# A change to a kernel

A Trainium2 kernel in Tile. Each change is traced through the code before it is run; then its result is given, and at the end why.

## The inputs

From the reference program:

~~~python
kernel_name = 'mk_sandwich_d1_jaxref_r4_263028'
_drawn_inputs = setup_inputs
def setup_inputs(seed: int=0):
    np.random.seed(seed)
    _w = jnp.asarray
    def _L0_attn_setup():
        import jax, jax.numpy as jnp
        import numpy as np
        B, S, DM = (2, 512, 512)
        H, KVH, HD = (16, 4, 128)
        REP = H // KVH
        ROPE_BASE = 10000.0
        EPS = 1e-06
        def _rope_tables(seq_len, dim):
            inv_freq = 1.0 / ROPE_BASE ** (jnp.arange(0, dim, 2, dtype=jnp.float32) / dim)
            t = jnp.arange(seq_len, dtype=jnp.float32)
            freqs = jnp.outer(t, inv_freq)
            emb = jnp.concatenate([freqs, freqs], -1)
            return (jnp.cos(emb), jnp.sin(emb))
        def _rotate_half(x):
            d = x.shape[-1] // 2
            return jnp.concatenate([-x[..., d:], x[..., :d]], axis=-1)
        key = jax.random.key(seed)
        k0, k1, k2, k3, k4 = jax.random.split(key, 5)
        w = lambda k, o, i: jax.random.normal(k, (o, i), jnp.float32) * (1.0 / np.sqrt(i))
        return {'x': jax.random.normal(k0, (B, S, DM), jnp.float32), 'Wq': w(k1, H * HD, DM), 'Wk': w(k2, KVH * HD, DM), 'Wv': w(k3, KVH * HD, DM), 'Wo': w(k4, DM, H * HD)}
    _L0_attn_in = _L0_attn_setup()
    def _L0_ffn_setup():
        import jax, jax.numpy as jnp
        import numpy as np
        def _sparsify_2to4(h):
            B, S, I = h.shape
            g = h.reshape(B, S, I // 4, 4)
            a = jnp.abs(g)
            _, idx = jax.lax.top_k(a, 2)
            pos = jnp.arange(4)
            mask = (pos == idx[..., 0:1]) | (pos == idx[..., 1:2])
            return (g * mask.astype(g.dtype)).reshape(B, S, I)
        key = jax.random.key(seed)
        k1, k2, k3, k4 = jax.random.split(key, 4)
        B, S, H, I = (4, 512, 512, 2048)
        x = jax.random.normal(k1, (B, S, H), dtype=jnp.float32)
        w_gate = jax.random.normal(k2, (H, I), dtype=jnp.float32) / np.sqrt(H)
        w_up = jax.random.normal(k3, (H, I), dtype=jnp.float32) / np.sqrt(H)
        w_down = jax.random.normal(k4, (I, H), dtype=jnp.float32) / np.sqrt(I)
        return {'x': x, 'w_gate': w_gate, 'w_up': w_up, 'w_down': w_down}
    _L0_ffn_in = _L0_ffn_setup()
    _d = {'L0_attn_x': _L0_attn_in['x'], 'L0_attn_Wq': _L0_attn_in['Wq'], 'L0_attn_Wk': _L0_attn_in['Wk'], 'L0_attn_Wv': _L0_attn_in['Wv'], 'L0_attn_Wo': _L0_attn_in['Wo'], 'L0_ffn_w_gate': _L0_ffn_in['w_gate'], 'L0_ffn_w_up': _L0_ffn_in['w_up'], 'L0_ffn_w_down': _L0_ffn_in['w_down']}
    _x0 = _d['L0_attn_x']
    _d['L0_attn_x'] = jax.random.normal(jax.random.fold_in(jax.random.key(seed), 1), (2, 1024, 512), dtype=_x0.dtype)
    del _x0
    return _d
def setup_inputs(seed=0):
    import zlib
    import numpy as np
    out = dict(_drawn_inputs(seed))
    spreads = {}
    factors = {}
    for name, (base, spread) in spreads.items():
        noise = np.random.default_rng([zlib.crc32(name.encode()), seed]).standard_normal(out[name].shape)
        drawn = base * np.exp(spread * noise) if base else spread * noise
        out[name] = jnp.asarray(drawn.astype(out[name].dtype))
    for name, factor in factors.items():
        out[name] = (out[name] * factor).astype(out[name].dtype)
    return out
~~~

## The kernel

This version passes the check below. Parts that the changes do not touch are left out, as marked.

~~~python
from contextlib import ExitStack
from functools import partial
import concourse.bass as bass
import concourse.tile as tile
from concourse import mybir
from concourse._compat import with_exitstack
from concourse.masks import make_identity
F32 = mybir.dt.float32
BF16 = mybir.dt.bfloat16
AF = mybir.ActivationFunctionType
ALU = mybir.AluOpType
PSUM = bass.MemoryType.PSUM
P = 128
B, S, DM = 2, 1024, 512
H, KVH, HD = 16, 4, 128
REP = H // KVH
DFF = 2048
NIC = DM // P
NC = S // P
NT = B * NC
NJB = DFF // 512
NM = NT // 4
LN_EPS = 1e-5
DEN_EPS = 1e-6
FACTORS = {1: (0, 0), 2: (1, 1), 3: (4, 2), 4: (2, 6), 5: (6, 3), 6: (3, 4), 7: (5, 5)}
@with_exitstack
def kernel_body(
# ... lines 28 to 30 left out
    wq: bass.AP,
    wk: bass.AP,
    wv: bass.AP,
    wo: bass.AP,
    w_gate: bass.AP,
    w_up: bass.AP,
    w_down: bass.AP,
    rope: bass.AP,
    out: bass.AP,
):
    nc = tc.nc
    const = ctx.enter_context(tc.tile_pool(name="const", bufs=1))
    small = ctx.enter_context(tc.tile_pool(name="small", bufs=3))
    dram = ctx.enter_context(tc.tile_pool(name="dram", bufs=1, space=bass.MemoryType.DRAM))
    ident = const.tile([P, P], F32, name="ident")
    make_identity(nc, ident)
    causal = const.tile([P, P], F32, name="causal")
    nc.gpsimd.memset(causal, 1.0)
    nc.gpsimd.affine_select(
        out=causal,
        in_=causal,
        compare_op=ALU.is_ge,
        fill=0.0,
        base=0,
# ... lines 55 to 62 stand in the diff
    ]
    d_dram = dram.tile([P, 7, NJB, 512], F32, name="d_dram")
    wkv_dram = dram.tile([P, 7, 2, 256], F32, name="wkv_dram")
    wq_dram = dram.tile([P, 7, 2, 512], F32, name="wq_dram")
    wo_dram = dram.tile([P, 7, 4, 256], F32, name="wo_dram")
    xf_dram = [dram.tile([P, 7, 2, P], F32, name=f"xf{c}") for c in range(NC)]
    qb_dram, ob_dram = (
        [[dram.tile([P, 4 * P], F32, name=f"{of}{k}{i}") for i in range(4)] for k in range(2)]
        for of in ("qb", "ob")
    )
    y_dram = [dram.tile([P, B, DM], F32, name=f"y{c}") for c in range(NC)]
# ... lines 74 to 92 stand in the diff
            return t[:, 0 : shape[1] * shape[2]].rearrange("p (h d) -> p h d", d=shape[2])
        def keep(b, name):
            t = keeps.tile(shape, F32, tag="keep", name=name)
            nc.scalar.copy(t, b)
            return t
        b = bank("cb")
        product(b, 1, True)
        s1 = keep(b, "u1")
        yield
        a = bank("ca")
        product(a, 2, True)
        nc.vector.tensor_tensor(c11, s1, a, ALU.add)
        yield
# ... lines 106 to 123 stand in the diff
        while live:
            live = [r for r in live if next(r, live) is not live]
    pool = {}
    half = [P, 2, 256]
    def place(m, tt):
        return tt // 2, 2 * m + tt % 2
    def combinations(t, b11, b12, b21, b22, engine=None):
        nc.vector.tensor_tensor(t[:, 0], b12, b11, ALU.subtract)
        nc.vector.tensor_tensor(t[:, 1], b22, t[:, 0], ALU.subtract)
        nc.vector.tensor_tensor(t[:, 2], b21, t[:, 1], ALU.subtract)
        (engine or nc.gpsimd).tensor_tensor(b12, b22, b12, ALU.subtract)
        return [b11, b21, b22, t[:, 0], t[:, 1], b12, t[:, 2]]
    def load_x2(m):
        xts = []
        for c in range(2 * m, 2 * m + 2):
            t = pool["fx"].tile([P, B, DM], F32, tag="fx", name="fx")
            nc.sync.dma_start(out=t, in_=x2_dram[c])
            xts.append(t)
        return [xts[tt % 2][:, tt // 2, :] for tt in range(4)]
    def ffn_normalize(xts):
        xns = []
        for tt in range(4):
            mean, rs = layernorm_scale(xts[tt], "f")
            xn = pool["ln"].tile([P, NIC, P], F32, tag="ln", name="fxn")
            normalize(xn.rearrange("p c d -> p (c d)"), xts[tt], mean, rs)
            xns.append(xn)
        return xns
    def ffn_input(xns, psum, tag, engine=None):
        xnT = pool["xs"].tile([P, NIC, 4 * P], F32, tag="fxnT", name="fxnT")
        for tt in range(4):
            pt = psum.tile([P, NIC, P], F32, tag=tag, name="psx")
            for j in range(NIC):
                nc.tensor.transpose(pt[:, j, :], xns[tt][:, j, :], ident)
            nc.scalar.copy(xnT[:, :, tt * P : (tt + 1) * P], pt)
            yield
        t = pool["xs"].tile([P, 3, 2, 256], F32, tag="fxt", name="fxt")
        yield combinations(
            t,
            xnT[:, 0:2, 0:256],
            xnT[:, 0:2, 256:512],
            xnT[:, 2:4, 0:256],
            xnT[:, 2:4, 256:512],
            engine,
        )
    def load_gu(weights, i):
        w = pool["ring"].tile([P, 2, 2, P], F32, tag="gu", name="wgu")
        of = weights[:, FACTORS[i][0], :]
        nc.sync.dma_start(out=w.rearrange("p k j c -> p (k j c)"), in_=of)
        return w
    def project_ffn(load, xf):
        def product(bank, i, start):
            xi = FACTORS[i][1]
            w = load(i)
            for j in range(2):
                for k in range(2):
                    nc.tensor.matmul(
# ... lines 180 to 184 left out
                        skip_group_check=True,
                    )
        return product
    def gate(xf, jb, s, psum, load=None):
        def done(g21):
            nc.scalar.activation(s[:, 1::2, 0:256], g21, AF.Silu)
        yield from strassen(
            (psum, pool["keeps"]),
            half,
            project_ffn(load or partial(load_gu, gu_dram[jb][0]), xf),
            s[:, 0::2, 0:256],
            s[:, 0::2, 256:512],
            s[:, 1::2, 256:512],
            done,
        )
        nc.scalar.activation(s[:, 1::2, 256:512], s[:, 1::2, 256:512], AF.Silu)
        nc.scalar.activation(s[:, 0::2, :], s[:, 0::2, :], AF.Silu)
    def up(xf, jb, s, h, psum):
        def done(u21):
            nc.vector.tensor_tensor(h[:, 1::2, 0:256], s[:, 1::2, 0:256], u21, ALU.mult)
        yield from strassen(
# ... lines 206 to 211 left out
            done,
# ... lines 213 to 215 left out
    def hidden(xf, jb, s=None):
        h = pool["h"].tile([P, 4, 512], F32, tag="h", name="h")
        if s is None:
            s = new_s("s")
            together(gate(xf, jb, s, pool["ps"]), up(xf, jb, s, h, pool["ps"]))
        else:
            together(up(xf, jb, s, h, pool["ps"]))
# ... lines 223 to 230 left out
        nc.vector.tensor_tensor(
            g0, a[:, 0:1, :].broadcast_to([P, 3, 512]), a[:, 1:4, :], ALU.is_ge
        )
        g1 = pool["m"].tile([P, 2, 512], BF16, tag="g1", name="g1")
        nc.vector.tensor_tensor(
            g1, a[:, 1:2, :].broadcast_to([P, 2, 512]), a[:, 2:4, :], ALU.is_ge
# ... lines 237 to 240 left out
        nc.vector.tensor_tensor(n[:, 0, :], g0[:, 0, :], g0[:, 1, :], ALU.add)
        nc.vector.tensor_tensor(n[:, 0, :], n[:, 0, :], g0[:, 2, :], ALU.add)
        nc.vector.tensor_tensor(n[:, 1, :], g1[:, 0, :], g0[:, 0, :], ALU.subtract)
        nc.vector.tensor_tensor(n[:, 1, :], n[:, 1, :], g1[:, 1, :], ALU.add)
        nc.vector.tensor_tensor(n[:, 2, :], g2, g0[:, 1, :], ALU.subtract)
        nc.vector.tensor_tensor(n[:, 2, :], n[:, 2, :], g1[:, 0, :], ALU.subtract)
        nc.vector.tensor_tensor(n[:, 3, :], g2, g1[:, 1, :], ALU.add)
        nc.vector.tensor_tensor(n[:, 3, :], n[:, 3, :], g0[:, 2, :], ALU.add)
        kept = ((2.0, ALU.is_ge), (1.0, ALU.is_ge), (0.0, ALU.is_ge), (1.0, ALU.is_le))
        for r, (count, op) in enumerate(kept):
            nc.vector.scalar_tensor_tensor(
                h[:, r, :], n[:, r, :], count, h[:, r, :], op, ALU.mult
            )
        t = pool["h"].tile([P, 3, 2, 256], F32, tag="ht", name="ht")
# ... lines 255 to 276 stand in the diff
                (pool["ps"], pool["keeps"]),
                half,
                product,
                y[:, 0:2, 0:256],
# ... lines 281 to 295 stand in the diff
    rctx = ctx.enter_context(ExitStack())
    def left(name, bufs, **more):
        return actx.enter_context(
            tc.tile_pool(name=name, bufs=bufs, reuse_waits="tile", **more)
        )
    def right(name, bufs):
        return rctx.enter_context(
            tc.tile_pool(name=name, bufs=bufs, side="right", reuse_waits="tile")
        )
    wo_pool = left("a_wo", 1)
    xp = left("a_x", 2)
    kv = left("a_kv", 2)
    qp = left("a_q", 2)
    ap_ = left("a_o", 1)
    stp = left("a_state", 2)
    ps_mm = left("ps_mm", 4, space=PSUM)
    ps_tr = left("ps_tr", 1, space=PSUM)
# ... lines 313 to 316 left out
    ln = right("a_ln", 2)
    rawp = right("a_raw", 2)
    def load_x(c):
        t = xp.tile([P, B, DM], F32, tag="x", name="x")
        nc.sync.dma_start(out=t, in_=x[:, c * P : (c + 1) * P, :].rearrange("b p d -> p b d"))
        return t
    def rows(w, first, blocks, col, width):
        return w[first * P : (first + blocks) * P, col : col + width].rearrange(
            "(k p) o -> p k o", p=P
        )
    def kv_quarter(gp, i, k):
        return rows((wk, wv)[i], 2 * k, 2, gp * 256, 256)
    def q_quarter(gp, i, k):
        return rows(wq, 2 * k, 2, (2 * gp + i) * 512, 512)
    def o_quarter(gp, i, k):
        return rows(wo, (2 * gp + k) * 4, 4, i * 256, 256)
    def new_factors(name, blocks, width):
        return (wo_pool if name == "wo" else wp).tile([P, 7, blocks, width], F32, tag=name, name=name)
    def sums(t, engine):
# ... lines 336 to 343 stand in the diff
            yield
# ... lines 345 to 361 stand in the diff
        for to, of in src(q):
            nc.sync.dma_start(out=to, in_=of)
        return view(q), dst
    def prepare(units):
        loaded = prepare_load(*units[0])
        written = None
        yield
        for n in range(len(units)):
            (a11, a12, a21, a22), dst = loaded
            if written:
                written()
            for k, a in enumerate((a11, a12, a22)):
                nc.sync.dma_start(out=dst(k), in_=a)
            yield
            if n + 1 < len(units):
                loaded = prepare_load(*units[n + 1])
            nc.gpsimd.tensor_tensor(a22, a21, a22, ALU.add)
            nc.gpsimd.tensor_tensor(a21, a11, a21, ALU.subtract)
            yield
            nc.gpsimd.tensor_tensor(a11, a22, a11, ALU.subtract)
            nc.gpsimd.tensor_tensor(a12, a12, a11, ALU.subtract)
            def written(dst=dst, sums=(a11, a12, a21, a22)):
                for k, a in enumerate(sums):
                    nc.sync.dma_start(out=dst(3 + k), in_=a)
            yield
        written()
    def whole(of):
        return lambda q: [(q, of)]
    def quarters(quarter, part):
        def src(q):
            for n, (i, k) in enumerate(((0, 0), (0, 1), (1, 0), (1, 1))):
                of = quarter(1, i, k)[:, part]
                yield q[:, n, :].rearrange("p (k c) -> p k c", c=of.shape[2]), of
        return src
# ... lines 396 to 405 left out
    def into_d(jb):
# ... lines 407 to 411 left out
    def prepare_all():
        yield from sums(wo_sb, nc.gpsimd)
        units = []
        for quarter, t, parts in (
            (kv_quarter, wkv_dram, (slice(0, 2),)),
            (q_quarter, wq_dram, (slice(0, 1), slice(1, 2))),
            (o_quarter, wo_dram, (slice(0, 2), slice(2, 4))),
        ):
            for part in parts:
                units.append((quarters(quarter, part), view_quarters, part_of(t, part)))
        for jb in range(NJB):
            for i, w in enumerate((w_gate, w_up)):
                units.append((whole(columns(w, jb)), view_gu, into_gu(gu_dram[jb][i])))
        for jb in range(NJB):
            of = w_down[jb * 512 : (jb + 1) * 512, :].rearrange("(p r) o -> p r o", r=4)
            units.append((whole(of), view_d, into_d(jb)))
        yield from prepare(units)
    preparing = prepare_all()
    def transposed(src):
        t = ps_tr.tile([P, 4, P], F32, tag="tr", name="pst")
# ... lines 432 to 435 left out
        t = qp.tile([P, 4, REP, 32], F32, tag="blocks", name="blocks", bufs=4)
# ... lines 437 to 451 left out
    def by_block(t):
        return t.rearrange("p h (u t) -> p h u t", t=32)
    xf = {}
    def step_normalize(n):
        xns = []
        for b in range(B):
            mean, rs = layernorm_scale(xt[n][:, b, :], "a")
            normalize(xt[n][:, b, :], xt[n][:, b, :], mean, rs)
            xns.append(xt[n][:, b, :].rearrange("p (c d) -> p c d", c=NIC))
        return xns
    def step_input(n, xns, batches=range(B)):
        if 0 in batches:
            xf[n] = ln.tile([P, 7, 2, P], F32, tag="xf", name="xf")
        t = xf[n]
        for b in batches:
            pt = transposed(xns[b])
            if b == 0:
                nc.scalar.copy(t[:, 0:2].rearrange("p q k d -> p (q k) d"), pt)
            else:
                nc.vector.tensor_tensor(t[:, 3], pt[:, 0:2, :], t[:, 0], ALU.subtract)
                nc.scalar.copy(t[:, 2], pt[:, 2:4, :])
        if 1 in batches:
            nc.vector.tensor_tensor(t[:, 4], t[:, 2], t[:, 3], ALU.subtract)
            nc.vector.tensor_tensor(t[:, 5], t[:, 4], t[:, 0], ALU.subtract)
            nc.vector.tensor_tensor(t[:, 6], t[:, 1], t[:, 4], ALU.subtract)
            nc.sync.dma_start(out=xf_dram[n], in_=t)
    def step_input_again(n):
        t = ln.tile([P, 7, 2, P], F32, tag="xf", name="xf")
        nc.sync.dma_start(out=t, in_=xf_dram[n - NC])
        xf[n] = t
    def project(w, x_):
        def product(bank, i, start):
            wi, xi = FACTORS[i]
            for k in range(2):
                nc.tensor.matmul(
                    bank.rearrange("p h d -> p (h d)"),
                    x_[:, xi, k, :],
                    w[:, wi, k, :],
                    start=(start and k == 0),
                    stop=(k == 1),
                    skip_group_check=True,
                )
# ... lines 494 to 503 stand in the diff
            u.rearrange("p h (t d) -> p (h t) d", t=2),
            src.rearrange("p h (t d) -> p (h t) d", t=2),
            cos,
            ALU.mult,
        )
        nc.vector.tensor_tensor(
            r.rearrange("p h (t d) -> p h t d", t=2),
            src.rearrange("p h (t d) -> p h t d", t=2)[:, :, ::-1, :],
            sin,
            ALU.mult,
        )
        nc.gpsimd.tensor_tensor(u, u, r, ALU.add)
        nc.scalar.activation(r, u, AF.Relu, scale=-1.0)
        nc.scalar.activation(r, r, AF.Exp, scale=-1.0)
        nc.vector.scalar_tensor_tensor(dst, u, 0.0, r, ALU.max, ALU.add)
# ... lines 519 to 525 stand in the diff
        v1[n] = v
        yield from strassen_a(
            256,
            project(weights[n // NC][0], xf[n]),
            raw[:, 0:2, :],
            raw[:, 2:4, :],
            v[:, 2:4, 0:HD],
# ... lines 533 to 550 stand in the diff
            project(weights[n // NC][1], xf[n]),
            raw[0],
            raw[2],
            raw[1],
            lambda t: feature(2, t),
        )
        for i, _ in enumerate(run):
            if i == 1:
                feature(0, raw[0])
            elif i == 4:
                feature(1, raw[1])
            elif i == 6:
                feature(3, raw[2])
            yield
    state = {}
    qT, am, o, blocks, landed = {}, {}, {}, {}, {}
    def q_store(n, i):
        store_blocks(q_blocks.pop((n, i)), qb_dram[n % 2][i])
# ... lines 569 to 575 stand in the diff
        b, j = GROUPS[i]
        sc = ps_sc.tile([P, REP, P], F32, tag="sc", name="sc")
        nc.tensor.matmul(
            sc.rearrange("p h t -> p (h t)"),
            kT[n][:, 2 * b + j, :],
            qT[n, i].rearrange("p h t -> p (h t)"),
            start=True,
            stop=True,
        )
        t = qp.tile([P, REP, P], F32, tag="am", name="am")
        nc.vector.tensor_tensor(
            t, sc, causal.unsqueeze(1).broadcast_to([P, REP, P]), ALU.mult
        )
        am[n, i] = t
    def attend(n, i):
        b, j = GROUPS[i]
        c = n % NC
        v = v1[n][:, 2 * b + j, :]
        nm = ps_nm.tile([P, 2, 512], F32, tag="nm", name="nm")
        nmv = nm[:, :, 0 : 2 * (HD + 1)].rearrange("p i (j d) -> p i j d", j=2)
        q, a = qT.pop((n, i)), am.pop((n, i))
        for h in range(REP):
            dst = nmv[:, h // 2, h % 2, :]
            if c > 0:
                nc.tensor.matmul(dst, q[:, h, :], state[b, j], start=True, stop=False)
            nc.tensor.matmul(dst, a[:, h, :], v, start=(c == 0), stop=True)
        if c < NC - 1:
            ds = nm[:, 0, 2 * (HD + 1) : 3 * (HD + 1)]
            nc.tensor.matmul(ds, kf[n][:, 2 * b + j, :], v, start=True, stop=True)
        den = small.tile([P, 2, 2], F32, tag="den", name="den")
        nc.vector.tensor_scalar_add(den, nmv[:, :, :, HD], DEN_EPS)
        nc.vector.reciprocal(den, den)
        t = qp.tile([P, REP, HD], F32, tag="o", name="o", bufs=1)
        for h in range(REP):
            nc.scalar.activation(
                t[:, h, :],
                nmv[:, h // 2, h % 2, 0:HD],
# ... lines 613 to 615 left out
        if n + 1 < STEPS:
            blocks[n, i] = turned(t)
        else:
            o[n, i] = t
        if c < NC - 1:
            new = stp.tile([P, HD + 1], F32, tag=f"s{b}{j}", name="state")
            if c == 0:
                nc.scalar.copy(new, ds)
            else:
                nc.vector.tensor_tensor(new, ds, state[b, j], ALU.add)
# ... lines 626 to 632 stand in the diff
        of[n, place] = t
        return t
    def o_store(n, i):
        store_blocks(blocks.pop((n, i)), ob_dram[n % 2][i])
    def o_load(n, i):
        landed["o", n, i] = load_blocks(ob_dram[n % 2][i])
    def o_copy(n, i, t=None):
        t = landed.pop(("o", n, i)) if t is None else t
        if i < 3:
# ... lines 642 to 653 stand in the diff
        gp, c = n // NC, n % NC
        w = weights[gp][2]
        def product(bank, i, start):
            wi, xi = FACTORS[i]
            for k in range(4):
                nc.tensor.matmul(
                    bank.rearrange("p h d -> p (h d)"),
                    of[n, xi][:, k, :],
                    w[:, wi, k, :],
                    start=(start and k == 0),
                    stop=(k == 3),
                    skip_group_check=True,
                )
        y = ap_.tile([P, B, DM], F32, tag="y", name="y", bufs=2)
        if gp == 1:
            part = ap_.tile([P, B, DM], F32, tag="part", name="ypart")
            nc.sync.dma_start(out=part, in_=y_dram[c])
            xr = load_x(c)
        yield from strassen_a(
            256,
            product,
            heads(y[:, 0, 0:256]),
            heads(y[:, 1, 0:256]),
            heads(y[:, 1, 256:512]),
            lambda t: nc.scalar.copy(heads(y[:, 0, 256:512]), t),
        )
        if gp == 0:
            later.append(lambda: nc.sync.dma_start(out=y_dram[c], in_=y))
            return
        for b in range(B):
# ... lines 684 to 698 stand in the diff
    def finish(g):
# ... lines 700 to 706 stand in the diff
        xts = load_x2(0)
        loaded = [
            {i: load_gu(gu_dram[jb][0], i) for i in (1, 2, 6, 5, 7, 4, 3)} for jb in range(2)
        ]
        return xts, loaded, ffn_normalize(xts)
    with tc.manual_schedule(
        engines={mybir.EngineType.PE, mybir.EngineType.Pool, mybir.EngineType.SP}
# ... lines 714 to 870 stand in the diff
            tc.tile_pool(name=f"f_{name}", bufs=bufs, reuse_waits="tile", **more)
        )
    late("wd", 3)
    late("h", 4)
    late("m", 1)
    late("y", 1)
    late("ps", 8, space=PSUM)
    for m in range(NM):
        hf = [hidden(xf, jb, gates.pop(0) if gates else None) for jb in range(NJB)]
# ... lines 880 to 888 stand in the diff
    import numpy as _np
    import concourse.bacc as _bacc
    import concourse.tile as _tile
    from concourse import mybir as _mybir
    from concourse.bass_utils import run_bass_kernel_spmd as _run
    given = {name: _np.asarray(a) for name, a in inputs.items()}
    def grouped(w):
        return w.reshape(DM, NJB, P, 4).transpose(0, 1, 3, 2).reshape(DM, DFF)
    inv_freq = _np.float32(1.0) / _np.float32(10000.0) ** (
        _np.arange(0, HD, 2, dtype=_np.float32) / _np.float32(HD)
    )
    freqs = _np.outer(_np.arange(S, dtype=_np.float32), inv_freq)
    cos, sin = _np.cos(freqs), _np.sin(freqs)
    laid_out = {
        "x": given["L0_attn_x"],
        "wq": given["L0_attn_Wq"].T,
        "wk": given["L0_attn_Wk"].T,
        "wv": given["L0_attn_Wv"].T,
        "wo": given["L0_attn_Wo"].T,
# ... lines 908 to 910 left out
        "rope": _np.stack([cos, -sin, sin], axis=1),
# ... lines 912 to 914 left out
    for name, a in laid_out.items():
        a = _np.ascontiguousarray(a)
        arrays[f"in_{name}_dram"] = a
        args.append(
            nc.dram_tensor(
                f"in_{name}_dram", a.shape, _mybir.dt.from_np(a.dtype), kind="ExternalInput"
            ).ap()
        )
    args.append(
        nc.dram_tensor("out_0_dram", (B, S, DM), _mybir.dt.float32, kind="ExternalOutput").ap()
# ... lines 925 to 929 left out
~~~

## The check

Each version is built for the chip and then run in the instruction-level simulator with its race detector on. The run must end, and the outputs must be finite and agree with the reference within bounds. A version can fail by a data race, a semaphore race, a deadlock, NaN or inf, wrong values, a read of memory that it has not written, or a refusal by the build. The simulator fills memory that was never written with NaN and refuses most reads of bytes that still belong to an earlier tile. Tile gives a tile its slot at its first write; tiles of one tag take their slots in the order in which the code first writes them, while other ready work may be reordered; a deadlock over slots is found when the kernel is built. The race detector takes semaphore waits and drains, with what follows from them, as order. Queue order serves between TensorE's matmuls and transposes, except in the row-tile case below; on another engine it does not order a compute instruction's write after an earlier compute instruction's read, whatever the distance. It also counts as data races, when nothing orders them, two engines on one PSUM bank and 32-partition quadrant, reads included; two matmuls from different row tiles of one tiling mode into one bank and quadrant; and two Pool instructions in which different Q7 cores both read or both write the same 16 partitions, the cores being counted from each operand's start partition. A wait on an engine's compute instruction covers its earlier compute instructions. Most reads of SBUF or PSUM bytes last written under another tensor's name are refused, padding included.

## Change 1, to the kernel above

~~~diff
--- before.py
+++ after.py
@@ -55,8 +55,6 @@
         pattern=[[1, P]],
         channel_multiplier=-1,
     )
-    eps = const.tile([P, 1], F32, name="eps")
-    nc.gpsimd.memset(eps, LN_EPS)
     gu_dram = [
         [dram.tile([P, 7, 512], F32, name=f"gs{jb}"), dram.tile([P, 7, 512], F32, name=f"us{jb}")]
         for jb in range(NJB)
@@ -74,19 +72,23 @@
     x2_dram = [dram.tile([P, B, DM], F32, name=f"x2_{c}") for c in range(NC)]
     def columns(w, j):
         return w[:, j * 512 : (j + 1) * 512].rearrange("(c p) o -> p c o", p=P)
-    def layernorm_scale(src, tag):
-        st = small.tile([P, nc.vector.BN_STATS_DIM], F32, tag=f"st{tag}", name="st")
-        nc.vector.bn_stats(st, src)
+    def layernorm_stats(src, tag):
+        st = small.tile([P, 2, nc.vector.BN_STATS_DIM], F32, tag=f"st{tag}", name="st")
+        nc.vector.bn_stats(st[:, 0, :], src)
+        return st
+    def layernorm_scale(src, tag, st=None):
+        if st is None:
+            st = layernorm_stats(src, tag)[:, 0:1, :]
+        else:
+            nc.vector.bn_stats(st[:, 1, :], src)
         mv = small.tile([P, nc.vector.BN_AGGR_DIM], F32, tag=f"mv{tag}", name="mv")
         nc.vector.bn_aggr(mv, st)
-        sd = small.tile([P, 1], F32, tag=f"sd{tag}", name="sd")
-        nc.scalar.activation(sd, mv[:, 1:2], AF.Sqrt, bias=eps)
         rs = small.tile([P, 1], F32, tag=f"rs{tag}", name="rs")
-        nc.vector.reciprocal(rs, sd)
+        nc.vector.tensor_scalar(rs, mv[:, 1:2], LN_EPS, -0.5, ALU.add, ALU.pow)
         return mv[:, 0:1], rs
     def normalize(dst, src, mean, rs):
         nc.vector.tensor_scalar(dst, src, mean, rs, ALU.subtract, ALU.mult)
-    def strassen(pools, shape, product, c11, c12, c22, done):
+    def strassen(pools, shape, product, c11, c12, c22, done, split=False):
         psum, keeps = pools
         def bank(name):
             t = psum.tile([P, 512], F32, tag="mm", name=name)
@@ -106,18 +108,22 @@
         product(b, 6, False)
         s2 = keep(b, "u2")
         yield
-        e = bank("ce")
+        rows = range(shape[1]) if split else [slice(0, shape[1])]
+        es = [bank("ce")[:, r] for r in rows]
+        e = es if split else es[0]
         product(e, 5, True)
         yield
         product(b, 7, False)
         s3 = keep(b, "u3")
-        nc.vector.tensor_tensor(c22, s3, e, ALU.add)
+        for r, er in zip(rows, es):
+            nc.vector.tensor_tensor(c22[:, r], s3[:, r], er, ALU.add)
         yield
         product(b, 4, False)
         done(b)
         yield
         product(e, 3, False)
-        nc.vector.tensor_tensor(c12, s2, e, ALU.add)
+        for r, er in zip(rows, es):
+            nc.vector.tensor_tensor(c12[:, r], s2[:, r], er, ALU.add)
         yield
     def together(*runs):
         live = list(runs)
@@ -255,22 +261,25 @@
         return combinations(
             t, h[:, 0:2, 0:256], h[:, 0:2, 256:512], h[:, 2:4, 0:256], h[:, 2:4, 256:512]
         )
-    def down(hf):
+    def down(hf, last):
         def product(bank, i, start):
             wi, hi = FACTORS[i]
             w = pool["wd"].tile([P, NJB, 2, 256], F32, tag="wd", name="wd")
             nc.sync.dma_start(out=w.rearrange("p b k c -> p b (k c)"), in_=d_dram[:, wi])
-            for jb in range(NJB):
-                for j in range(2):
-                    for k in range(2):
-                        nc.tensor.matmul(
-                            bank[:, j, :],
-                            hf[jb][hi][:, k, j * P : (j + 1) * P],
-                            w[:, jb, k, :],
-                            start=(start and jb == 0 and j == 0 and k == 0),
-                            stop=(jb == NJB - 1 and j == 1 and k == 1),
-                            skip_group_check=True,
-                        )
+            split = isinstance(bank, list)
+            blocks = [(jb, j) for jb in range(NJB) for j in range(2)]
+            if split:
+                blocks.sort(key=lambda block: block[1])
+            for jb, j in blocks:
+                for k in range(2):
+                    nc.tensor.matmul(
+                        bank[j] if split else bank[:, j, :],
+                        hf[jb][hi][:, k, j * P : (j + 1) * P],
+                        w[:, jb, k, :],
+                        start=(start and jb == 0 and k == 0 and (split or j == 0)),
+                        stop=(jb == NJB - 1 and (split or j == 1) and k == 1),
+                        skip_group_check=True,
+                    )
         y = pool["y"].tile([P, 4, DM], F32, tag="y", name="y")
         together(
             strassen(
@@ -281,15 +290,19 @@
                 y[:, 2:4, 0:256],
                 y[:, 2:4, 256:512],
                 lambda t: nc.scalar.copy(y[:, 0:2, 256:512], t),
+                last,
             )
         )
         return y
-    def ffn_output(m, tt, xt_, y):
+    def ffn_output(m, tt, xt_, y, last):
         b, c = place(m, tt)
-        mean, rs = layernorm_scale(y, "y")
+        if last:
+            mean, rs = layernorm_scale(y[:, 0:256], "y", layernorm_stats(y[:, 256:512], "y"))
+        else:
+            mean, rs = layernorm_scale(y, "y")
         yn = pool["ln"].tile([P, DM], F32, tag="ln", name="fyn")
         normalize(yn, y, mean, rs)
-        nc.gpsimd.tensor_tensor(yn, xt_, yn, ALU.add)
+        (nc.vector if last else nc.gpsimd).tensor_tensor(yn, xt_, yn, ALU.add)
         nc.sync.dma_start(out=out[b, c * P : (c + 1) * P, :], in_=yn)
     STEPS = 2 * NC
     actx = ctx.enter_context(ExitStack())
@@ -336,8 +349,8 @@
         a11, a12, a22, s2, s4, s3, s1 = (t[:, i] for i in range(7))
         for o, i0, i1, op in (
             (s1, s3, a22, ALU.add),
+            (s2, s1, a11, ALU.subtract),
             (s3, a11, s3, ALU.subtract),
-            (s2, s1, a11, ALU.subtract),
             (s4, a12, s2, ALU.subtract),
         ):
             engine.tensor_tensor(o, i0, i1, op)
@@ -345,17 +358,21 @@
     def load_quarters(t, quarter, engines):
         for n, (place, i, k) in enumerate(((0, 0, 0), (1, 0, 1), (5, 1, 0), (2, 1, 1))):
             engines[n % len(engines)].dma_start(out=t[:, place], in_=quarter(0, i, k))
-    xt = {0: load_x(0)}
+    def load_rope(n):
+        t = rawp.tile([P, 3, HD // 2], F32, tag="rope", name="rope")
+        c = n % NC
+        nc.sync.dma_start(out=t, in_=rope[c * P : (c + 1) * P])
+        rope_sb[n] = t
+    xt, rope_sb = {}, {}
+    xt[0] = xp.tile([P, B, DM], F32, tag="x", name="x")
+    for b, engine in enumerate((nc.sync, nc.scalar)):
+        engine.dma_start(out=xt[0][:, b, :], in_=x[b, 0:P, :])
     wkv_sb = new_factors("wkv", 2, 256)
     load_quarters(wkv_sb, kv_quarter, (nc.scalar, nc.sync))
     wq_sb = new_factors("wq", 2, 512)
-    load_quarters(wq_sb, q_quarter, (nc.scalar, nc.sync))
-    rope_sb = rawp.tile([P, NC, 3, HD // 2], F32, name="rope_sb", bufs=1)
-    nc.scalar.dma_start(out=rope_sb, in_=rope.rearrange("(c p) t d -> p c t d", p=P))
-    xt[1] = load_x(1)
+    load_quarters(wq_sb, q_quarter, (nc.sync, nc.scalar))
+    load_rope(0)
     wo_sb = new_factors("wo", 4, 256)
-    load_quarters(wo_sb, o_quarter, (nc.sync,))
-    xt[2] = load_x(2)
     weights = {0: (wkv_sb, wq_sb, wo_sb)}
     def prepare_load(src, view, dst):
         q = prep.tile([P, 4, 512], F32, tag="q", name="wraw")
@@ -494,10 +511,10 @@
         return product
     def strassen_a(width, product, c11, c12, c22, done):
         return strassen((ps_mm, qp), [P, width // HD, HD], product, c11, c12, c22, done)
-    def features(src, c, dst):
+    def features(src, n, dst):
         half = HD // 2
-        cos = rope_sb[:, c, 0, :].unsqueeze(1).broadcast_to([P, 8, half])
-        sin = rope_sb[:, c, 1:3, :].unsqueeze(1).broadcast_to([P, 4, 2, half])
+        cos = rope_sb[n][:, 0, :].unsqueeze(1).broadcast_to([P, 8, half])
+        sin = rope_sb[n][:, 1:3, :].unsqueeze(1).broadcast_to([P, 4, 2, half])
         u = rawp.tile([P, 4, HD], F32, tag="u", name="u")
         r = rawp.tile([P, 4, HD], F32, tag="r", name="r")
         nc.vector.tensor_tensor(
@@ -519,7 +536,6 @@
     kf, kT, v1, q_blocks = {}, {}, {}, {}
     GROUPS = ((0, 0), (1, 1), (0, 1), (1, 0))
     def kv_products(n):
-        c = n % NC
         raw = rawp.tile([P, 4, HD], F32, tag="raw", name="kraw", bufs=4)
         v = kv.tile([P, 4, HD + 1], F32, tag="v1", name="v1")
         nc.gpsimd.memset(v[:, :, HD : HD + 1], 1.0)
@@ -533,18 +549,17 @@
             lambda t: nc.scalar.copy(v[:, 0:2, 0:HD], t),
         )
         f = kv.tile([P, 4, HD], F32, tag="kf", name="kf")
-        features(raw, c, f)
+        features(raw, n, f)
         kf[n] = f
     def k_transposed(n):
         t = kv.tile([P, 4, P], F32, tag="kT", name="kT")
         nc.scalar.copy(t, transposed(kf[n]))
         kT[n] = t
     def q_products(n):
-        c = n % NC
         raw = [rawp.tile([P, REP, HD], F32, tag="raw", name="qraw", bufs=4) for _ in range(3)]
         def feature(i, src):
             f = qp.tile([P, REP, HD], F32, tag="qf", name="qf", bufs=1)
-            features(src, c, f)
+            features(src, n, f)
             q_blocks[n, i] = turned(f)
         run = strassen_a(
             512,
@@ -569,7 +584,7 @@
     def q_load(n, i):
         landed["q", n, i] = load_blocks(qb_dram[n % 2][i])
     def q_copy(n, i):
-        t = qp.tile([P, REP, P], F32, tag="qT", name="qT")
+        t = qp.tile([P, REP, P], F32, tag="qT", name="qT", bufs=3)
         nc.scalar.copy(by_block(t), landed.pop(("q", n, i)))
         qT[n, i] = t
     def scores(n, i):
@@ -626,7 +641,7 @@
             state[b, j] = new
     def heads(t):
         return t.rearrange("p (h d) -> p h d", d=HD)
-    later = []
+    later, last = [], []
     of = {}
     def factor(n, place, bufs):
         t = ap_.tile([P, REP, P], F32, tag=f"of{place}", name="of", bufs=bufs)
@@ -642,12 +657,15 @@
             place = (0, 2, 1)[i]
             nc.scalar.copy(by_block(factor(n, place, 1 if place == 1 else 2)), t)
         else:
-            t1, t2, t3, t4 = (factor(n, 3 + k, 1) for k in range(4))
-            nc.vector.tensor_tensor(by_block(t1), t, by_block(of[n, 0]), ALU.subtract)
-            nc.vector.tensor_tensor(t2, of[n, 2], t1, ALU.subtract)
-            t3_engine = nc.gpsimd if n + 1 < STEPS else nc.vector
-            t3_engine.tensor_tensor(t3, t2, of[n, 0], ALU.subtract)
-            nc.vector.tensor_tensor(t4, of[n, 1], t2, ALU.subtract)
+            nc.vector.tensor_tensor(
+                by_block(factor(n, 3, 1)), t, by_block(of[n, 0]), ALU.subtract
+            )
+    def o_sums(n):
+        t2, t3, t4 = (factor(n, 4 + k, 1) for k in range(3))
+        nc.vector.tensor_tensor(t2, of[n, 2], of[n, 3], ALU.subtract)
+        t3_engine = nc.gpsimd if n + 1 < STEPS else nc.vector
+        t3_engine.tensor_tensor(t3, t2, of[n, 0], ALU.subtract)
+        nc.vector.tensor_tensor(t4, of[n, 1], t2, ALU.subtract)
     def o_transposed(n, i):
         o_copy(n, i, by_block(transposed(o.pop((n, i)))))
     def o_products(n):
@@ -684,15 +702,20 @@
             nc.gpsimd.tensor_tensor(y[:, b, :], y[:, b, :], part[:, b, :], ALU.add)
             mean, rs = layernorm_scale(y[:, b, :], "o")
             normalize(y[:, b, :], y[:, b, :], mean, rs)
-            nc.gpsimd.tensor_tensor(xr[:, b, :], xr[:, b, :], y[:, b, :], ALU.add)
-        later.append(lambda: nc.sync.dma_start(out=x2_dram[c], in_=xr))
+        def residual():
+            for b in range(B):
+                nc.gpsimd.tensor_tensor(xr[:, b, :], xr[:, b, :], y[:, b, :], ALU.add)
+            last.append(lambda: nc.sync.dma_start(out=x2_dram[c], in_=xr))
+        later.append(residual)
     def load_pass(place, name, blocks, width, of_):
         t = new_factors(name, blocks, width)
-        for f in range(7):
-            nc.sync.dma_start(out=t[:, f], in_=of_[:, f])
         w = list(weights.get(1, (None,) * 3))
         w[place] = t
         weights[1] = tuple(w)
+        for i in (1, 2, 6, 5, 7, 4, 3):
+            f = FACTORS[i][0]
+            nc.sync.dma_start(out=t[:, f], in_=of_[:, f])
+            yield
     def run(g, times):
         for _ in range(times):
             next(g, None)
@@ -700,7 +723,7 @@
         for _ in g:
             pass
     def begin_ffn():
-        for name, bufs in (("ring", 16), ("fx", 4), ("ln", 4), ("xs", 1), ("keeps", 4), ("s", 2)):
+        for name, bufs in (("ring", 15), ("fx", 4), ("ln", 4), ("xs", 1), ("keeps", 4), ("s", 2)):
             pool[name] = ctx.enter_context(
                 tc.tile_pool(name=f"f_{name}", bufs=bufs, side="right", reuse_waits="tile")
             )
@@ -714,157 +737,170 @@
     ):
         with tc.manual_schedule(engines={mybir.EngineType.DVE}):
             xns = step_normalize(0)
-            finish(sums(wkv_sb, nc.vector))
+            finish(sums(wkv_sb, nc.gpsimd))
             step_input(0, xns)
-            finish(sums(wq_sb, nc.vector))
+        xt[1] = load_x(1)
+        load_rope(1)
+        load_quarters(wo_sb, o_quarter, (nc.sync,))
+        xt[2] = load_x(2)
+        wq_sums = sums(wq_sb, nc.gpsimd)
+        run(wq_sums, 2)
         finish(kv_products(0))
+        finish(wq_sums)
         qpr = q_products(0)
         xns = step_normalize(1)
         run(qpr, 5)
+        q_store(0, 0)
         step_input(1, xns)
         finish(qpr)
+        k_transposed(0)
+        q_store(0, 1)
+        q_load(0, 0)
+        q_store(0, 2)
+        q_load(0, 1)
+        q_store(0, 3)
+        qpr = q_products(1)
+        run(qpr, 4)
+        q_copy(0, 0)
+        q_load(0, 2)
+        scores(0, 0)
+        q_copy(0, 1)
         kvp = kv_products(1)
-        run(kvp, 5)
-        k_transposed(0)
-        finish(kvp)
-        for i in range(4):
-            q_store(0, i)
-        for i in range(2):
-            q_load(0, i)
-        q_copy(0, 0)
-        qpr = q_products(1)
-        run(qpr, 2)
-        scores(0, 0)
-        none = iter(())
+        run(kvp, 3)
+        opr = wo_loads = iter(())
         for n in range(STEPS):
             more = n + 1 < STEPS
-            opr = o_products(n - 1) if n > 0 else none
             def first(i):
-                next(preparing, None)
                 if i == 1:
                     while later:
-                        later.pop()()
-                if i < 3:
-                    q_copy(n, i + 1)
+                        later.pop(0)()
+                if i == 2:
+                    while last:
+                        last.pop(0)()
+                if i < 2:
+                    q_copy(n, i + 2)
                 elif more:
-                    q_copy(n + 1, 0)
+                    q_copy(n + 1, i - 2)
+                if i > 0 and not more:
+                    o_transposed(n, i - 1)
+                if i < 2 and n > 0:
+                    o_copy(n - 1, i + 2)
+                elif i > 1 and more:
+                    o_copy(n, i - 2)
                 if i == 2 and more:
-                    q_store(n + 1, 1)
-                if i == 3 and more:
                     q_store(n + 1, 3)
-                if not more:
-                    if i > 0:
-                        o_transposed(n, i - 1)
-                elif i > 1:
-                    o_load(n, i - 2)
-                if i < 2 and n > 0:
-                    o_load(n - 1, i + 2)
-            def second(i):
-                if more and i > 1:
-                    o_copy(n, i - 2)
-                elif i < 2 and n > 0:
-                    o_copy(n - 1, i + 2)
-                if i < 2:
-                    q_load(n, i + 2)
-                elif more:
-                    q_load(n + 1, i - 2)
-                if more and i in (1, 2):
-                    q_store(n + 1, (0, 2)[i - 1])
-                if more and i > 0:
+                if i > 0 and more:
                     o_store(n, i - 1)
                 elif i == 0 and n > 0:
                     o_store(n - 1, 3)
+                if i == 0:
+                    q_load(n, 3)
+                elif more:
+                    q_load(n + 1, i - 1)
+                if i > 0 and more:
+                    o_load(n, i - 1)
+                elif i == 0 and n > 0:
+                    o_load(n - 1, 3)
+                if i == 2 and n + 2 < STEPS:
+                    load_rope(n + 2)
+                next(preparing, None)
+            def second(i):
+                for k in ((0,), (1, 2), (), ())[i] if more else ():
+                    q_store(n + 1, k)
                 attend(n, i)
                 if i < 3:
                     scores(n, i + 1)
                 elif more:
                     scores(n + 1, 0)
-            if n + 3 < NC:
-                xt[n + 3] = load_x(n + 3)
-            if n == 0:
-                first(0)
-                run(qpr, 1)
-                second(0)
-                run(qpr, 1)
-                first(1)
-                run(qpr, 1)
-                xns = step_normalize(2)
-                second(1)
-                finish(qpr)
-                first(2)
-                k_transposed(1)
-                second(2)
-                step_input(2, xns, [0])
-                first(3)
-                step_input(2, xns, [1])
-                second(3)
-                continue
             if not more:
                 break
-            kvp = kv_products(n + 1)
-            qpr = q_products(n + 1)
+            if 0 < n and n + 2 < NC:
+                xt[n + 2] = load_x(n + 2)
+            if n > 0:
+                qpr = q_products(n + 1)
             first(0)
-            run(kvp, 5)
-            second(0)
-            finish(kvp)
-            if n + 1 == NC - 1:
-                load_pass(0, "wkv", 2, 256, wkv_dram)
-            run(qpr, 2)
-            first(1)
-            run(qpr, 3)
+            if n > 0:
+                run(qpr, 2)
             if n + 2 < NC:
                 xns = step_normalize(n + 2)
+            if n > 0:
+                run(qpr, 2)
+            run(wo_loads, 2)
+            second(0)
+            opr = o_products(n - 1) if n > 0 else opr
+            first(1)
+            finish(qpr)
+            wq_loads = wkv_loads = iter(())
+            if n + 2 == NC:
+                wq_loads = load_pass(1, "wq", 2, 512, wq_dram)
+            if n > 0:
+                kvp = kv_products(n + 1)
+                run(kvp, 3)
+            run(wq_loads, 2)
+            run(wo_loads, 3)
             second(1)
-            finish(qpr)
-            if n + 1 == NC - 1:
-                load_pass(1, "wq", 2, 512, wq_dram)
             first(2)
-            k_transposed(n + 1)
-            if NC <= n + 2 < STEPS:
-                step_input_again(n + 2)
-            run(opr, 2)
+            finish(kvp)
+            if n + 2 == NC:
+                wkv_loads = load_pass(0, "wkv", 2, 256, wkv_dram)
+            if n > 0:
+                o_sums(n - 1)
             if n + 2 < NC:
                 step_input(n + 2, xns, [0])
-            second(2)
-            run(opr, 3)
-            if n + 2 == STEPS:
+            elif n + 2 < STEPS:
+                step_input_again(n + 2)
+            else:
                 finish(preparing)
                 rctx.close()
                 xts, loaded, xns = begin_ffn()
+                parts = ffn_input(xns, ps_mm, "mm", nc.vector)
+            run(opr, 2)
+            run(wq_loads, 2)
+            run(wkv_loads, 3)
+            second(2)
             first(3)
+            run(wq_loads, 2)
+            run(wkv_loads, 2)
+            run(opr, 1)
+            k_transposed(n + 1)
+            run(opr, 2)
             if n + 2 < NC:
                 step_input(n + 2, xns, [1])
+            elif n + 2 == STEPS:
+                run(parts, 1)
+            run(opr, 1)
+            run(wq_loads, 1)
+            run(wkv_loads, 2)
             second(3)
             finish(opr)
             if n == NC:
-                load_pass(2, "wo", 4, 256, wo_dram)
-        parts = ffn_input(xns, ps_tr, "tr", nc.vector)
+                wo_loads = load_pass(2, "wo", 4, 256, wo_dram)
+                run(wo_loads, 2)
+        run(parts, 3)
+        xf = next(parts)
         gates = [new_s("s") for _ in range(2)]
+        early = [gate(xf, jb, gates[jb], ps_mm, loaded[jb].get) for jb in range(2)]
         first(0)
-        next(parts)
         second(0)
-        next(parts)
+        run(early[0], 4)
+        opr = o_products(n - 1)
         first(1)
-        next(parts)
+        finish(early[0])
         second(1)
-        next(parts)
-        xf = next(parts)
-        early = [gate(xf, jb, gates[jb], ps_mm, loaded[jb].get) for jb in range(2)]
-        run(opr, 3)
         first(2)
-        run(opr, 3)
+        o_sums(n - 1)
+        run(opr, 4)
         second(2)
+        first(3)
         finish(opr)
-        run(early[0], 4)
-        first(3)
-        finish(early[0])
         second(3)
         run(early[1], 4)
         o_transposed(n, 3)
+        o_sums(n)
         finish(early[1])
         finish(o_products(n))
-        while later:
-            later.pop()()
+        while later or last:
+            (later or last).pop(0)()
     actx.close()
     def late(name, bufs, **more):
         pool[name] = ctx.enter_context(
@@ -880,9 +916,10 @@
         if m + 1 < NM:
             xts_next = load_x2(m + 1)
             *_, xf = ffn_input(ffn_normalize(xts_next), pool["ps"], "mm")
-        y = down(hf)
+        end = m + 1 == NM
+        y = down(hf, end)
         for tt in range(4):
-            ffn_output(m, tt, xts[tt], y[:, tt, :])
+            ffn_output(m, tt, xts[tt], y[:, tt, :], end and tt >= 2)
         if m + 1 < NM:
             xts = xts_next
 def kernel(**inputs):
~~~

### Trace

1. The diff, hunk by hunk.
 - `eps` is removed. `layernorm_scale` now uses a [P,2,6] stats tile and `ALU.add, ALU.pow` on the Vector engine instead of Sqrt and reciprocal.
 - `strassen` gains `split`: two "mm" banks for `e`, one per row. `down` and `ffn_output` gain `last`.
 - `sums` computes s2 before it overwrites s3.
 - `rope_sb` becomes one [P,3,64] tile per step, tag "rope", two slots. The x, Wq and rope loads move between queues.
 - Tag "qT" gets 3 slots. `o_copy` loses its last three differences to `o_sums`. `later` is divided into `later` and `last`.
 - `load_pass` becomes a generator. Pool "ring" goes from 16 to 15.
 - The prologue, the loop and the tail are reordered. In particular q_products(1) and kv_products(1) are both opened before the loop.

2. Layer norm. `nc.vector.tensor_scalar(rs, mv[:, 1:2], LN_EPS, -0.5, ALU.add, ALU.pow)` gives (var + 1e-5)^-0.5, the former value. Its operands are SBUF and immediates. For the last block, `st[:, 0, :]` is written from columns 256:512 and `st[:, 1, :]` from 0:256, and both are written before `bn_aggr(mv, st)` reads them. Otherwise only `[:, 0:1, :]` is passed, so the unwritten half is not read. No printed line still uses `eps`.

3. Split `e`. `bank("ce")[:, r]` for r = 0, 1 gives [P,256] views in two separate banks. In `down` the blocks are sorted by j, so for each j the first matmul is jb=0, k=0, and it has start True when `start` is. Each bank's bits are cleared once by its own matmul, and product 3 with start False then adds over the same columns. With one group per bank, the Trainium skill's PSUM page and its rule on `first_mm` clearing a whole bank are respected. `c22[:, r]`, `s3[:, r]` and `er` are all [P,256]. Values hold.

4. `sums`. Old: s1 = s3 + a22; s3 = a11 - s3; s2 = s1 - a11. The new order only moves s2 earlier. It reads s1 and a11, and neither is touched by the s3 line. `run(wq_sums, 2)` does s1 and s2, and `finish(wq_sums)` stands before `q_products(0)`, so every factor is traced before it is read.

5. Rope slots. load_rope(0) and load_rope(1) take both slots; first(2) of trip n loads n+2 into the slot of step n. The features of step n are all traced by trip n-1 (for n = 0, in the prologue). At n = 14 and above the load is skipped by `n + 2 < STEPS`. The reads at step n find a tile written under its own name.

6. qT slots. Before the loop (0,0) and (0,1) are copied; first(0) copies (0,2), which fills three. first(1) copies (0,3) and needs (0,0) to be free; its last reader, `scores(0, 0)` in the prologue, stands before it, and so does `attend(0, 0)` in second(0), which pops it. A middle trip has the same distance: copy i+2 follows attend i-1.

7. Tag "blocks", 4 slots. The order per step is q0, o0, q1, q2, q3, o1, o2, o3. q3 needs q0 stored: second(0) does that. o1 needs o0 stored: first(1). o2 and o3 need q1 and q2 stored: second(1), ahead of `attend`. The next q0 needs q3 stored: first(2). No wait points backwards here.

8. Tag "keep" in pool `qp`. `strassen_a` passes `(ps_mm, qp)`, and `keep` allocates `keeps.tile(shape, F32, tag="keep", name=name)` without `bufs`, so the pool's own count holds: `qp = left("a_q", 2)`, two slots. One strassen writes u1 in segment 1 (last read by c11 in segment 2), u2 in segment 3 (last read by c12 in segment 7), and u3 in segment 5 (read by c22 there). A single run needs two slots at its peak: u2 and u3. The question is whether two `strassen_a` runs are now open at once.

9. Prologue by hand. `qpr = q_products(1)`, `run(qpr, 4)`: each `next` of q_products passes one strassen yield, so products 1, 2, 6 and 5 are traced. u1q is free after c11; u2q is live and stays live until segment 7 of qpr. Then `kvp = kv_products(1)`, `run(kvp, 3)`: u1k takes the other slot, is freed by its c11, and u2k takes that slot in segment 3. Both slots now hold u2q and u2k. PSUM "mm" is no obstacle: bq, eq, bk and a short-lived ak make four.

10. First trip, n = 0. `if n > 0: run(qpr, 2)` is skipped. After first(0), second(0) and first(1) comes `finish(qpr)`. Segment 5: `product(b, 7, False)`, then `s3 = keep(b, "u3")`, which needs a third "keep" slot. Who can free one?
 - u2q is freed by `nc.vector.tensor_tensor(c12[:, r], s2[:, r], er, ALU.add)` in segment 7. That needs product 3 of qpr, which follows product 4 on the tensor queue, whose order is fixed by `manual_schedule`. Product 4 writes the same bank b that u3 must first read. So u2q waits on u3.
 - u2k is freed by c12 of kvp, which needs products 5, 7, 4 and 3 of kvp. `finish(kvp)` is traced only after first(2), behind all of qpr on the tensor queue, product 4 included. So u2k also waits on u3.
 Could u3q take its slot before u2k? Tiles of one tag are first written in code order, and u2k is written in the prologue, before u3q. Even the free-pool choice of slots does not help, as two live tiles occupy two slots. The cycle is closed on every schedule.

11. Was this overlap there before? The old prologue ran kv_products(1) to its end with `finish(kvp)` before q_products(1) began, and old loop trips finished kvp before `run(qpr, 2)`. In the new trips n > 0, `finish(qpr)` stands before `kv_products(n + 1)`, and `finish(kvp)` before `run(opr, 2)`, so one run at a time. In the tail, `early` keeps its tiles in `pool["keeps"]`, separate from `qp`. Only n = 0 overlaps.

12. Remaining places. `o_sums(n - 1)` at trip n follows o_copy(n-1, 3) in first(1), so of[n-1, 3] exists before it is read, and it precedes `run(opr, 2)`. The weights of load_pass are entered in `weights[1]` before the first `yield`, while the DMAs follow in the product order 1, 2, 6, 5, 7, 4, 3. In the tail, `later` runs before `last`, and `residual` appends to `last` before the loop ends. Nothing here is met earlier than step 10, as the slot cycle is found when the kernel is built.

13. Weighing. The slot cycle on "keep" (u2q, u2k, u3q in two slots) follows from printed lines alone and does not depend on timing. No other fault was found. The forecast is that the build should stop with a deadlock over the "keep" slots.

Verdict before the run: it deadlocks (chance of passing: 4 in 100).

### Result

The version deadlocked.

~~~text
DeadlockException: Deadlock detected!
Tile u3_521 (needed by I-522, InstTensorCopy from kernel.py::98) is waiting for a slot of tag 'keep' of pool 'a_q' (bufs=2); all of that tag's slots are held by u2_426, u2_458.
If the tiles on a line above must be live at the same time, raise bufs= for their tag or give some of them another tag.
  line 963, in kernel: with _tile.TileContext(nc) as tc:
~~~

## Trying a fix

Step 10 found this fault: `u3_521` is the third kept product of `q_products(1)`, and the holders `u2_426` and `u2_458` are the u2 tiles of that run and of `kv_products(1)`, in the two slots of `a_q`. The repair must keep the second run closed until `finish(qpr)`.

~~~diff
--- before.py
+++ after.py
@@ -766,6 +766,4 @@
         scores(0, 0)
         q_copy(0, 1)
-        kvp = kv_products(1)
-        run(kvp, 3)
         opr = wo_loads = iter(())
         for n in range(STEPS):
@@ -834,7 +832,6 @@
             if n + 2 == NC:
                 wq_loads = load_pass(1, "wq", 2, 512, wq_dram)
-            if n > 0:
-                kvp = kv_products(n + 1)
-                run(kvp, 3)
+            kvp = kv_products(n + 1)
+            run(kvp, 3)
             run(wq_loads, 2)
             run(wo_loads, 3)
~~~

Trip 0 now opens `kv_products(1)` after `finish(qpr)`, as every later trip does, so at most u2 and u3 of one run are live. No tile size or slot count grows; a third "keep" slot would add 2 KiB per partition. `kvp` is set before `finish(kvp)`, and `k_transposed(1)` and `scores(1, 0)` still follow it. The remaining risk is a later fault that the build had not reached. Chance of passing: 84 in 100.

The patched version was refused by the build.

~~~text
DOES NOT COMPILE: (TensorScalarPtr: I-190)Source Kernel "kernel:"File "kernel.py",line 87 [INTERNAL_ERROR] [NCC_IXCG864] ISA check failed
 6# 0x000055E1302BF59B in bin/walrus_driver
[cut]
~~~

### A second try, on top of the first

The slot deadlock is gone: the build now passes slot allocation and stops in code generation, so a second fault that the first one hid shows. The message names `TensorScalarPtr`, I-190, at line 87. Counting from the hunk that starts at line 72, line 87 is `nc.vector.tensor_scalar(rs, mv[:, 1:2], LN_EPS, -0.5, ALU.add, ALU.pow)`; `normalize` is at line 90 and stands unchanged from the passing kernel. The message gives no field for the failed ISA check and its end is cut, but the new elements are `ALU.pow` and its immediates, so the refused form is likely that pair. Step 2 checked its value and operands, but not whether the build takes the instruction. The repair has to supply the same value by instructions that the build took before: `AF.Sqrt` with the `eps` bias, then `reciprocal`. All layer norms share this one function, and no other printed line uses `ALU.pow`.

~~~diff
--- before.py
+++ after.py
@@ -56,4 +56,6 @@
         channel_multiplier=-1,
     )
+    eps = const.tile([P, 1], F32, name="eps")
+    nc.gpsimd.memset(eps, LN_EPS)
     gu_dram = [
         [dram.tile([P, 7, 512], F32, name=f"gs{jb}"), dram.tile([P, 7, 512], F32, name=f"us{jb}")]
@@ -85,5 +87,6 @@
         nc.vector.bn_aggr(mv, st)
         rs = small.tile([P, 1], F32, tag=f"rs{tag}", name="rs")
-        nc.vector.tensor_scalar(rs, mv[:, 1:2], LN_EPS, -0.5, ALU.add, ALU.pow)
+        nc.scalar.activation(rs, mv[:, 1:2], AF.Sqrt, bias=eps)
+        nc.vector.reciprocal(rs, rs)
         return mv[:, 0:1], rs
     def normalize(dst, src, mean, rs):
~~~

The refused instruction is gone and both replacements were accepted before. `rs` takes the root in place, as `den` does with its reciprocal, so no `sd` tile returns; its space makes up for the doubled `st`, and only the small `eps` comes back as before. The split `bn_stats` and the reordered loop stay. A later refusal, a race or a wrong value hidden until now is the main risk. Chance of passing: 77 in 100.

The patched version passed the check.

The pass confirms the later opening of `kv_products(1)` and the Sqrt form together; no run tested the second patch alone, and the patched version was not run on a chip. Both faults are cured for the check. The prologue overlap of the two runs and the Vector-only root are given up. "must keep the second run closed" is too strong: a third "keep" slot would also break the cycle. "The repair has to supply the same value by instructions that the build took before" is also too strong: any instructions that the build accepts and that give the value would serve. That the space of `sd` makes up for the doubled `st` rests on the size `BN_STATS_DIM`, which is not printed. What in the instruction the ISA check refused stays open.

## Why change 1 failed

The deciding rule comes from the code and the first message: the `keep` tiles live at once may not exceed the tag's `bufs`, and here each release lies behind product 4 of `q_products(1)` on the PE order that `manual_schedule` fixes. Before the change, `finish(kvp)` stood ahead of `q_products(1)`, so one `strassen_a` run was open at a time.

The second fault was hidden by the first. An instruction that Tile can schedule must still pass the back end's ISA check, and the new `tensor_scalar` with `ALU.add` and `ALU.pow` did not. The rule comes from that refusal, which does not tell whether the operation or its use with these operands is at fault. Before the change, `AF.Sqrt` and `reciprocal` stood there.

On a chip. The build stops while the instructions are being ordered, so no program exists and nothing reaches a chip.

The trace in hindsight. Step 10 decided the first fault, on the slot count of step 8 and the prologue trace of step 9; these three hold.

Step 2 checked the value and the operands of the `ALU.pow` line but not whether the build takes the instruction, and the build refused it. Step 13's "No other fault was found" missed this second fault.

Step 1's "[P,2,6]" puts a number on `BN_STATS_DIM`, which is not printed; nothing in the verdict rests on it.

The failing version stopped over the slots, so it did not run in the simulator. The split of `e`, the order in `sums`, and the rope, qT and "blocks" slots of steps 3 to 7 ran in the patched version, which passed.

To carry over. When a change leaves one generator suspended and starts another that draws on the same tag, count the tiles each holds at its suspension plus what the one resumed next still needs, against the tag's `bufs`, and check whether a release lies behind the waiting write on a fixed engine order. A new operation needs its own check that the build accepts it, since a right value does not show that.
